# A change to a kernel

A Trainium2 kernel in Tile for eight cores. Each change is traced through the code before it is run; then its result is given, and at the end why.

## The inputs

From the reference program:

~~~python
kernel_name = 'mk_adj_ffn_d1_adj_r2_55d0ba'
~~~

The reference program's inputs, by name, type and shape, before any split over the cores:

~~~text
x: bfloat16 [4096, 256]
adj: bfloat16 [4096, 4096]
L0_gnn_W: bfloat16 [256, 256]
L0_gnn_b: bfloat16 [256]
L0_ffn_W_fc1: bfloat16 [512, 256]
L0_ffn_b_fc1: bfloat16 [512]
L0_ffn_W_in: bfloat16 [2048, 512]
L0_ffn_conv_w: bfloat16 [1024, 4]
L0_ffn_conv_b: bfloat16 [1024]
L0_ffn_W_xproj: bfloat16 [64, 1024]
L0_ffn_W_dt: bfloat16 [1024, 32]
L0_ffn_b_dt: bfloat16 [1024]
L0_ffn_A_log: bfloat16 [1024, 16]
L0_ffn_D: bfloat16 [1024]
L0_ffn_W_out: bfloat16 [512, 1024]
L0_ffn_W_fc2: bfloat16 [256, 512]
L0_ffn_b_fc2: bfloat16 [256]
~~~

## The kernel

This version passes the check below. Parts that the changes do not touch are left out, as marked.

~~~python
from concourse import mybir, bass
F32 = mybir.dt.float32
BF = mybir.dt.bfloat16
ALU = mybir.AluOpType
AF = mybir.ActivationFunctionType
ET = mybir.EngineType
# ... lines 7 to 13 stand in the diff
        "L0_ffn_conv_w": (AX, None),
        "L0_ffn_conv_b": (AX,),
        "L0_ffn_W_xproj": (None, AX),
        "L0_ffn_W_dt": (AX, None),
        "L0_ffn_b_dt": (AX,),
        "L0_ffn_A_log": (AX, None),
        "L0_ffn_D": (AX,),
    }
class Buf:
    def __init__(self, tag):
        self.tag, self.users, self.held = tag, [], False
class Node:
    def __init__(self, flex, opts, fn, deps, pos, acq, rel, dma, lat, grp):
        self.flex = flex
        self.opts, self.fn, self.deps, self.pos = opts, fn, deps, pos
        self.acq, self.rel, self.dma, self.lat, self.grp = acq, rel, dma, lat, grp
        self.start = self.end = self.done = None
        self.eng = None
class Sched:
# ... lines 33 to 35 left out
    def add(self, eng, cost, fn, deps=(), pos=0.0, acq=(), rel=(), dma=0, lat=0, grp=None, coll=False, behind=None, after=0):
        opts = eng if isinstance(eng, dict) else {eng: cost}
        n = Node(isinstance(eng, dict), opts, fn, [d for d in deps if d is not None], pos, list(acq), list(rel), dma, lat, grp)
        n.coll, n.behind, n.after = coll, behind, after
# ... lines 40 to 43 left out
    def run(self):
# ... lines 45 to 57 left out
        while pend:
# ... lines 59 to 115 left out
            if pend:
                if not events:
                    raise RuntimeError("no schedule: %s %s %s %s" % (used, lock, [(b.tag, [(u.fn.__code__.co_firstlineno, u.pos, u.done) for u in b.users]) for b in relq if b.tag == "m"], [(m.pos, m.fn.__code__.co_firstlineno, m.opts, [b.tag for b in m.acq]) for m in pend[:8]]))
# ... lines 119 to 121 left out
    def fits(self, n, used):
        need = {}
        for b in n.acq:
            need[b.tag] = need.get(b.tag, 0) + 1
        return not any(used[k] + v > self.caps[k] for k, v in need.items())
def kernel(tc, ins, outs):
# ... lines 128 to 130 left out
    Wg, bg = ins["L0_gnn_W"], ins["L0_gnn_b"]
    Wfc1, bfc1 = ins["L0_ffn_W_fc1"], ins["L0_ffn_b_fc1"]
    Win = ins["L0_ffn_W_in"]
    cw, cb_ = ins["L0_ffn_conv_w"], ins["L0_ffn_conv_b"]
    Wx, Wdt, bdt = ins["L0_ffn_W_xproj"], ins["L0_ffn_W_dt"], ins["L0_ffn_b_dt"]
# ... lines 136 to 142 stand in the diff
    add = sd.add
    with tc.sbuf_pool(name="sb", bufs=1) as sb, tc.psum_pool(name="ps", bufs=1) as ps, \
            tc.tile_pool(name="dr", bufs=1, space=bass.MemoryType.DRAM) as dr:
        def mt(shape, dt=F32, name="m"):
            return ps.tile(shape, dt, name=name, tag="m", bufs=CAP["m"])
        def wt(tag, shape, dt=BF, name=None):
            return sb.tile(shape, dt, name=name or tag, tag=tag, bufs=CAP[tag])
        def ct(name, shape, dt=F32):
            return sb.tile(shape, dt, name=name)
        idn = ct("idn", [128, 128], BF)
        nc.gpsimd.memset(idn[:], 0.0)
        nc.gpsimd.affine_select(out=idn[:], in_=idn[:], compare_op=ALU.not_equal, fill=1.0,
                                base=0, pattern=[[-1, 128]], channel_multiplier=1)
        ones = ct("ones", [128, 1], BF)
        nc.vector.memset(ones[:], 1.0)
        onesr = ct("onesr", [1, H], BF)
# ... lines 159 to 179 left out
        dgw = ct("dgw", [128, 4, 128], BF)
        dgD = ct("dgD", [128, 128], BF)
        cbt = ct("cbt", [128, 1])
        WxT = ct("WxT", [128, 64], BF)
        Wd = ct("Wd", [128, 128], BF)
        bdr = ct("bdr", [1, 128], BF)
        Aneg = ct("Aneg", [128, 16])
        Wo = ct("Wo", [128, 8, 256], BF)
        hl = ct("hl", [128, 16])
        mv = ct("mv", [128, NG, 2])
        lnv = ct("lnv", [128, NG])
        lrs = ct("lrs", [128, NG])
        lsum = ct("lsum", [128, NG])
        cwn = ct("cwn", [128, 4], BF)
        cbn = ct("cbn", [128, 1], BF)
        dpn = ct("dpn", [128, 1], BF)
        wxn = ct("wxn", [64, 128], BF)
        wdn = ct("wdn", [128, 32], BF)
        aln = ct("aln", [128, 16], BF)
        bf1 = ct("bf1", [128, 4], BF)
        cwf = ct("cwf", [128, 4])
# ... lines 201 to 209 stand in the diff
            def op():
                o = mk()
                st["o"] = o
                st["cm"] = tc.collective(replica_groups=RG, shared_outs=[o[part]], sems=1)
                st["cc"] = st["cm"].__enter__()
            def trig():
                cc, o = st["cc"], st["o"]
                (sem,) = cc.sems
                inc = cc.remote_dma_broadcast_einops(o[part], src()[part], remote_sem=sem, **kw)
                cc.wait_inc(sem, inc, acquire=[o[part]])
                st["cm"].__exit__(None, None, None)
                R[key] = o
                R["trig", key] = cc.last_trigger
            cb = Buf("c")
            a = add("G", 60, op, list(opn_deps), pos, acq=list(acq) + [cb], dma=1, lat=300, after=900)
            n = add("G", 60, trig, list(deps) + [a], pos, rel=list(rel) + [cb], dma=nbytes, lat=500, coll=True)
# ... lines 226 to 228 left out
        def load(q, fn, nbytes, pos, deps=(), acq=(), k=1):
            return add(q, 460 * k, fn, deps, pos, acq=acq, dma=nbytes, lat=1300)
        LD = []
        def qload(o, i):
            d = nc.sync.dma_start(out=o, in_=i)
            if len(LD) > 1:
                tc.add_manual_dep(d.ins, LD[-2].ins.name, mybir.DependencyInfo(
                    mybir.DependencyClass.Sync, mybir.DependencyReason.DATA), reason="short DMA queue")
            LD.append(d)
        def qadd(fn, deps, pos, nbytes, acq=(), rel=(), **kw):
            q = Buf("dq")
            return add("S", 460, fn, deps, pos, acq=list(acq) + [q], rel=list(rel) + [q], dma=nbytes, lat=1300, **kw)
# ... lines 241 to 250 left out
                def f(g=g, hh=hh):
                    t = R["an", g, hh] = wt("bc", [128, 2048], name="an")
                    nc.sync.dma_start(out=t[:], in_=rows(adj, g, slice(hh * 2048, hh * 2048 + 2048), pid))
# ... lines 254 to 256 left out
            def f(g=g):
                nc.sync.dma_start(out=xs[:, 8 * g:8 * g + 8, :],
                                  in_=x[1024 * g:1024 * g + 1024, :].rearrange("(p r) f -> p r f", r=8))
            ld_xs.append(load("S", f, 512 << 10, -97))
        stn = []
        for g in range(NG):
            def f(g=g):
                st = sb.tile([128, 6], F32, name="st", tag="st", bufs=2)
                nc.vector.bn_stats(st[:], xo[:, g, :])
                nc.vector.bn_aggr(mv[:, g, :], st[:])
# ... lines 267 to 271 left out
        for g in range(NG):
            for q in range(4):
                mb = Buf("m")
# ... lines 275 to 281 left out
                def f2(e, g=g, q=q):
# ... lines 283 to 292 left out
        def cp(e, o, i):
            if e == "A":
                nc.scalar.copy(o, i)
            else:
                ENG[e].tensor_copy(o, i)
        n1 = add("A", 220, lambda: nc.scalar.activation(lrs[:], R["rs"][:], AF.Ln, bias=onef[:]), rsn[-1:], -95, rel=[rsb])
        n_ds = add("A", 220, lambda: nc.scalar.activation(dself[:], lrs[:], AF.Exp, scale=-0.5), [n1], -94)
        n2 = add("V", 80, lambda: nc.vector.tensor_tensor(lsum[:], lnv[:], lrs[:], ALU.add), [n1, lnv_n], -95)
        n3 = add("A", 220, lambda: nc.scalar.activation(sc[:, :, 0], lsum[:], AF.Exp, scale=-0.5), [n2], -95)
        n4 = add("V", 80, lambda: nc.vector.scalar_tensor_tensor(sc[:, :, 1], mv[:, :, 0], -1.0, sc[:, :, 0],
                                                                 ALU.mult, ALU.mult), [n3], -95)
# ... lines 304 to 306 left out
        def wload(key, shape, mk, nbytes, deps, tag="bc", q=False):
# ... lines 308 to 320 left out
            def f():
                for o, i in pairs:
                    nc.sync.dma_start(out=o, in_=i)
            return load("S", f, nbytes, wpos, deps, k=len(pairs))
        l_wg = wload("wgn", [128, 2, 256], lambda t: [(t[:], Wg[:, :].rearrange("(a p) f -> p a f", p=128))], 131072, [n_sc])
        l_bg = cload([(bgb[:], bg[None, :].to_broadcast([128, 256]))], 65536, [n_sc])
# ... lines 327 to 331 left out
        l_s2 = cload([(wxn[:], Wx[:, :]), (wdn[:], Wdt[:, :]), (aln[:], Alog[:, :]), (bdr[:], bdt[None, :]),
# ... lines 333 to 335 left out
            def f(e, b=b):
                s0, s1 = scall[:, b % 8, b // 8, 0:1], scall[:, b % 8, b // 8, 1:2]
                if e == "A":
                    nc.scalar.activation(xs[:, b, :], xs[:, b, :], AF.Identity, bias=s1, scale=s0)
                else:
                    ENG[e].tensor_scalar(xs[:, b, :], xs[:, b, :], s0, s1, ALU.mult, ALU.add)
            xsn.append(add({"V": 260, "A": 493, "G": 540}, 0, f, [n_sc, ld_xs[b // 8]], -80 + .01 * b))
        xson = [add({"V": 260}, 0, lambda e, g=g: ENG[e].tensor_scalar(
            xso[:, g, :], xo[:, g, :], sc[:, g, 0:1], sc[:, g, 1:2], ALU.mult, ALU.add), [n4], -93 + g) for g in range(NG)]
        def pe_ev(mmcost, mm, evcosts, ev, deps, pos, rel=(), acq2=(), rel2=()):
            b = Buf("m")
            a = add("T", mmcost, mm, deps, pos, acq=[b], rel=rel)
            return add(evcosts, 0, ev, [a], pos, rel=[b] + list(rel2), acq=acq2)
        def f():
            tw = R["tw"] = mt([128, 2, 2, 128], BF, name="tw")
            for a in range(2):
                for k in range(2):
                    nc.tensor.transpose(tw[:, k, a, :], R["wgn"][:, a, k * 128:(k + 1) * 128], idn[:])
        n_wg = pe_ev(260, f, {"V": 330, "A": 600}, lambda e: cp(e, WgT[:].rearrange("p k (a o) -> p k a o", a=2), R["tw"][:]),
                     [l_wg], -78, rel=[nb["wgn"]])
        def f():
            tw = R["tw2"] = mt([128, 4, 2, 128], BF, name="tw2")
            for uz in range(2):
                for m in range(4):
                    nc.tensor.transpose(tw[:, m, uz, :], R["wu_n"][:, uz, m * 128:(m + 1) * 128], idn[:])
# ... lines 361 to 364 left out
        n_wi = pe_ev(560, f, {"V": 640, "A": 920}, evw, [l_wu], -77, rel=[nb["wu_n"]],
                     acq2=[wTb])
        def f():
            wps = R["wps"] = mt([128, 2, 256], F32, name="wps")
            for k in range(2):
                for m in range(4):
                    nc.tensor.matmul(wps[:, k, :], lhsT=R["fc1n"][:, m, k * 128:(k + 1) * 128],
                                     rhs=R["winT"][:, m, :, :].rearrange("p a b -> p (a b)"), start=(m == 0), stop=(m == 3))
        n_uz = pe_ev(1000, f, {"V": 600, "A": 600}, lambda e: cp(e, Wuz[:], R["wps"][:]), [n_wi, l_f1], -76, rel=[nb["fc1n"], wTb])
        def f():
            bps = R["bps"] = mt([128, 2], F32, name="bps")
            for uz in range(2):
                for m in range(4):
                    nc.tensor.matmul(bps[:, uz:uz + 1], lhsT=R["winT"][:, m, uz, :], rhs=bf1[:, m:m + 1],
                                     start=(m == 0), stop=(m == 3))
        n_buz = pe_ev(250, f, {"V": 100, "A": 220}, lambda e: cp(e, buz[:], R["bps"][:]), [n_wi, l_s1], -76, rel=[wTb])
        def f():
            nc.vector.tensor_copy(cwf[:], cwn[:])
            for k in range(4):
                nc.vector.tensor_scalar(dgw[:, k, :], idn[:], cwf[:, k:k + 1], None, ALU.mult)
            nc.vector.tensor_copy(cbt[:], cbn[:])
        n_cw = add("V", 800, f, [l_s1], -75)
        def f():
            nc.vector.tensor_copy(dpf[:], dpn[:])
            nc.vector.tensor_scalar(dgD[:], idn[:], dpf[:], None, ALU.mult)
        n_dp = add("V", 350, f, [l_s2], -74)
        def f():
            t3 = R["tw3"] = mt([128, 64], BF, name="tw3")
            nc.tensor.transpose(t3[:], wxn[:], idn[0:64, 0:64])
        n_wx = pe_ev(100, f, {"V": 150, "A": 300}, lambda e: cp(e, WxT[:], R["tw3"][:]), [l_s2], -74)
        def f():
            t4 = R["tw4"] = mt([32, 128], BF, name="tw4")
            nc.tensor.transpose(t4[:], wdn[:], idn[:])
        def f2(e):
            cp(e, Wd[0:32, :], R["tw4"][:])
            cp(e, Wd[64:96, :], R["tw4"][:])
        n_wd = pe_ev(100, f, {"V": 300}, f2, [l_s2], -73)
        n_ae = add("A", 220, lambda: nc.scalar.activation(aex[:], aln[:], AF.Exp), [l_s2], -73)
        n_an = add("V", 80, lambda: nc.vector.tensor_scalar(Aneg[:], aex[:], -1.0, None, ALU.mult), [n_ae], -73)
        f2b = Buf("bc")
        n_wo = []
        def outw(gate):
# ... lines 407 to 411 left out
            l_wo = [wload(("won", j), [128, 4, 512], lambda t, j=j: [(t[:], Wout[:, j * 512:(j + 1) * 512].rearrange(
                "(a p) c -> p a c", p=128))], 524288, [gate], q=True) for j in range(2)]
            def f():
                tw = R["tw5"] = mt([128, 4, 2, 128], BF, name="tw5")
                for a in range(2):
                    for m in range(4):
                        nc.tensor.transpose(tw[:, m, a, :], R["fc2n"][:, a, m * 128:(m + 1) * 128], idn[:])
            def ev2(e):
                R["f2T"] = wt("bc", [128, 4, 256], name="wld")
                cp(e, R["f2T"][:], R["tw5"][:].rearrange("p m a o -> p m (a o)"))
            n_f2 = pe_ev(560, f, {"A": 920}, ev2, [l_f2], 0.2, rel=[nb["fc2n"]], acq2=[f2b])
            for cpr in range(4):
                def f(cpr=cpr):
                    wop = R["wop", cpr] = mt([128, 2, 256], F32, name="wop")
                    for j in range(2):
                        for m in range(4):
                            cl = (cpr % 2) * 256 + j * 128
                            nc.tensor.matmul(wop[:, j, :], lhsT=R["won", cpr // 2][:, m, cl:cl + 128],
                                             rhs=R["f2T"][:, m, :], start=(m == 0), stop=(m == 3))
                n_wo.append(pe_ev(1000, f, {"A": 600},
# ... lines 432 to 448 stand in the diff
                for k in range(2):
                    def f(k=k, q=q):
                        if k == 0 and q == 0:
                            R["gs", c] = ps.tile([128, 2, RW], F32, name="gs", tag="g", bufs=1)
                        gs = R["gs", c]
                        for jb in range(q * 8, q * 8 + 8):
                            nc.tensor.matmul(gs[:, k, :], lhsT=xs[:, jb, k * 128:(k + 1) * 128],
                                             rhs=adjT[:, gr, jb, sl], start=(jb == 0 and k == 0), stop=False,
                                             skip_group_check=True)
                        if q == 3:
                            nc.tensor.matmul(gs[:, k, :], lhsT=xso[sl, gr, k * 128:(k + 1) * 128], rhs=idn[sl, sl],
                                             start=False, stop=True, skip_group_check=True)
                    prev = add("T", 500, f, [prev] + xsn[q * 8:q * 8 + 8] + ([xson[gr]] if q == 3 else []) +
                               [evac[gr, q]], p0 + .0001 * (k + 2 * q), acq=[gb] if k == 0 and q == 0 else [])
            p = p0 + .001
            gstb, mb = Buf("gst"), Buf("m")
            def f():
                R["gst", c] = wt("gst", [128, 2, RW])
                nc.scalar.copy(R["gst", c][:], R["gs", c][:])
            n = add("A", 270, f, [prev], p, acq=[gstb], rel=[gb])
            def f():
                xp = R["xp", c] = mt([128, 256], F32, name="xp")
                for k in range(2):
# ... lines 472 to 491 stand in the diff
                nc.scalar.activation(rstd[sl], rstd[sl], AF.Exp, scale=-0.5)
            n5 = add("A", 450, f, [n], p)
            xnb, mb2, xtb = Buf("xn"), Buf("m"), Buf("xt")
            def f():
                xn = R["xn", c] = wt("xn", [128, 256])
                nc.vector.tensor_scalar(xn[sl], R["x1", c][sl], R["m2", c][sl, 0:1], R["rstd", c][sl], ALU.subtract, ALU.mult)
            n = add("V", 320, f, [n5], p, acq=[xnb], rel=[x1buf])
            def f():
                xtp = R["xtp", c] = mt([128, 2, RW], BF, name="xtp")
                for k in range(2):
                    nc.tensor.transpose(xtp[:, k, :], R["xn", c][sl, k * 128:(k + 1) * 128], idn[sl, sl])
            n = add("T", 150, f, [n], p, acq=[mb2], rel=[xnb])
            def f():
                R["xt", c] = wt("xt", [128, 2, RW])
                nc.scalar.copy(R["xt", c][:], R["xtp", c][:])
            n = n_xt = add("A", 270, f, [n], p, acq=[xtb], rel=[mb2])
            evb = Buf("ev")
            nev = N["ev", c] = coll(("ev", c), lambda: wt("ev", [128, 8, 2, RW]), lambda: R["xt", c], [n], [n5], p,
                                    4096 * RW, acq=[evb], rel=[xtb], repeat="R p k t -> S p R k t")
            urb = B["ur", c] = Buf("ur")
            def f():
                ur = R["ur", c] = wt("ur", [128, 3 + T])
# ... lines 514 to 521 stand in the diff
            for h in range(nh_):
                mb = Buf("m")
                def f(h=h):
                    uu = R["uu", c, h] = mt([128, H], F32, name="uu")
                    for k in range(2):
                        nc.tensor.matmul(uu[:].rearrange("p (i r) -> p i r", r=8), lhsT=Wuz[:, k, 0:128],
                                         rhs=evh(h, k), start=(k == 0), stop=(k == 1))
                n = add("T", 500, f, [nev, n_uz], p, acq=[mb], rel=[evb])
                def f(h=h):
                    nc.scalar.activation(R["ur", c][:, 3 + h * H:3 + (h + 1) * H], R["uu", c, h][:], AF.Identity,
                                         bias=buz[:, 0:1])
                N["uu", c, h] = N["uul", c] = add("A", 580, f, [n, nh, n_buz], p, rel=[mb])
            usb, zsb, Pb = Buf("us"), Buf("zs"), Buf("P")
            B["us", c], B["zs", c] = usb, zsb
            g = ("silu", c)
            cvb = {}
            for h in range(nh_):
                cvb[h] = Buf("m")
                def f(h=h):
                    cv = R["cv", c, h] = mt([128, H], F32, name="cv")
                    for k in range(4):
                        nc.tensor.matmul(cv[:], lhsT=dgw[:, k, :], rhs=R["ur", c][:, h * H + k:h * H + k + H],
                                         start=(k == 0), stop=(k == 3))
                N["cv", c, h] = add("T", 960, f, [N["uu", c, i] for i in range(h + 1)] + [n_cw], p, acq=[cvb[h]], rel=[urb])
            def f():
                R["us", c], R["zs", c] = wt("us", [128, T]), wt("zs", [128, 8, RW])
                nc.scalar.preload_act_table_set("silu_and_others")
            nsw = add("A", 1290, f, [n_xt if c == 0 else N["uu", c, nh_ - 1]], p, grp=None if c == 0 else g,
                      acq=[usb, zsb])
            usn, zsn = [], []
            for h in range(nh_):
                def f(h=h):
                    nc.scalar.activation(R["us", c][:, h * H:(h + 1) * H], R["cv", c, h][:], AF.Silu, bias=cbt[:])
                usn.append(add("A", 580, f, [N["cv", c, h], nsw], p, rel=[cvb[h]], grp=g))
            N["us", c] = usn
            for h in range(nh_):
                mb = Buf("m")
                def f(h=h):
                    zz = R["zz", c, h] = mt([128, H], F32, name="zz")
                    for k in range(2):
                        nc.tensor.matmul(zz[:].rearrange("p (i r) -> p i r", r=8), lhsT=Wuz[:, k, 128:256],
                                         rhs=evh(h, k), start=(k == 0), stop=(k == 1))
                nz = add("T", 500, f, [nev, N["cv", c, nh_ - 1]], p + .0005 * (h + 1), acq=[mb], rel=[evb])
                def f(h=h):
# ... lines 566 to 605 stand in the diff
            hs = slice(64 * h, 64 * h + 64)
            us = slice(off, off + H)
            B["dl", ui], dub, dTb = Buf("dl"), Buf("du"), Buf("duT")
            B["duT", ui] = dTb
            mb, eb = Buf("m"), Buf("e")
            def f():
# ... lines 612 to 618 stand in the diff
            def f2():
                e = R["e", ui]
                nc.scalar.activation(e[:], e[:], AF.Exp, bias=c40[:], scale=-1.0)
            def f3():
                e = R["e", ui]
                nc.scalar.activation(e[:], e[:], AF.Ln, bias=onef[:])
            n = add("A", 571, f1, [n], p, acq=[eb])
            n = add("A", 613, f2, [n], p)
            n = add("A", 613, f3, [n], p)
            def f():
                R["dl", ui] = wt("dl", [128, H], F32)
                nc.vector.tensor_tensor(R["dl", ui][:], R["vp", ui][:], R["e", ui][:], ALU.max)
            n = N["dl", ui] = add("V", 610, f, [n], p, rel=[mb, eb], acq=[B["dl", ui]])
            def f(e):
                R["du", ui] = wt("du", [128, H])
                ENG[e].tensor_tensor(R["du", ui][:], R["dl", ui][:], R["us", c][:, us], ALU.mult)
            n = N["du", ui] = add({"V": 610} if ui == 0 else {"G": 1120}, 0, f, [n, N["us", c][h]], p,
                                  rel=[B["us", c], B["dl", ui]], acq=[dub])
            if ui == 0:
                B["du", 0] = dub
                N["duT", 0], N["dgl", 0] = n, []
                return
            def f():
                t = R["dTp", ui] = mt([128, 4, 128], BF, name="dTp")
                for m in range(4):
                    nc.tensor.transpose(t[:, m, :], R["du", ui][:, 128 * m:128 * m + 128], idn[:])
            def f2(e):
                R["duT", ui] = wt("duT", [128, 4, 128])
                cp(e, R["duT", ui][:], R["dTp", ui][:])
            N["duT", ui] = pe_ev(300, f, {"A": 480}, f2, [n], p, rel=[dub], acq2=[dTb])
            BTb, dgb = Buf("BT"), Buf("dg")
            B["dg", ui] = dgb
            def f():
                t = R["BTp", ui] = mt([128, 4, 64], BF, name="BTp")
                for m in range(4):
                    nc.tensor.transpose(t[:, m, :], R["S", c][hs, 128 * m:128 * m + 128], idn[hs, hs])
# ... lines 655 to 679 stand in the diff
            def load_c(g):
                b = B["Ct", ui, g] = Buf("bc")
                def f():
                    t = R["Ct", ui, g] = wt("bc", [128, 4, T], name="Ct")
                    qload(t[:], R["bcd", c][None, 16 + 4 * g:20 + 4 * g, off:off + T].to_broadcast([128, 4, T]))
                N["Ct", ui, g] = qadd(f, [N["bcd", c, off // H],
                                                   N.get(("scan", ui + (4 * g - 5) // 16, (4 * g - 5) % 16))],
                                     p0 + (4 * g - 5) * dp, 1024 * T, acq=[b])
            for s in range(16):
# ... lines 689 to 691 left out
                ab, bb, hb, pb = Buf("at"), Buf("b"), Buf("ht"), Buf("pt")
                def f(s=s):
                    at = R["at", ui, s] = wt("at", [128, T], F32)
                    nc.scalar.activation(at[:], R["dl", ui][:], AF.Exp, scale=Aneg[:, s:s + 1])
                na = add("A", 615, f, [N["dl", ui], n_an], p0 + (s - 2) * dp, behind=N.get("exp"), acq=[ab],
                         rel=[B["dl", ui]])
                N["exp"] = na
                if ui == 0:
                    if j == 0:
# ... lines 701 to 707 stand in the diff
                    def fb(e, s=s, g=g, j=j):
                        b = R["b", ui, s] = wt("bt", [128, T])
                        ENG[e].tensor_tensor(b[:], R["du", 0][:], R["Bt", g][:, j, :], ALU.mult)
# ... lines 711 to 718 stand in the diff
                else:
                    nb_ = add("T", 280, f, [N["duT", ui]] + N["dgl", ui], p0 + (s - 1) * dp, behind=N.get("mul"),
                              acq=[bb], rel=[B["duT", ui], B["dg", ui]])
                N["mul"] = nb_
                def f(s=s):
                    ht = R["ht", ui, s] = wt("ht", [128, T])
                    init = 0.0 if ui == 0 else hl[:, s:s + 1]
                    nc.vector.tensor_tensor_scan(ht[:], R["at", ui, s][:], R["b", ui, s][:], init, ALU.mult, ALU.add)
                ns = add("V", 1120 if ui == 0 else 1180, f, [na, nb_, N.get(("hl", ui - 1, s))], p0 + s * dp,
                         behind=N.get("scan"), acq=[hb], rel=[ab, bb])
                N["scan", ui, s] = N["scan"] = ns
                if not final:
                    def f(s=s):
                        nc.scalar.copy(hl[:, s:s + 1], R["ht", ui, s][:, T - 1:T])
                    N["hl", ui, s] = add("A", 190, f, [ns], p0 + (s + 1) * dp, rel=[hb])
                def f(e, s=s, g=g, j=j):
                    pt = R["pt", ui, s] = wt("pt", [128, T])
                    ENG[e].tensor_tensor(pt[:], R["ht", ui, s][:], R["Ct", ui, g][:, j, :], ALU.mult)
                vc = {"V": 338}
                nm = add(vc if final and s > 13 else {**vc, "G": 1107}, 0, f, [ns, N["Ct", ui, g]],
                         p0 + (s + 1) * dp, acq=[pb], rel=[hb, B["Ct", ui, g]])
                def f(s=s):
                    if s == 0:
                        R["y", ui] = ps.tile([128, T], F32, name="y", tag="y", bufs=2)
                    nc.tensor.matmul(R["y", ui][:], lhsT=idn[:], rhs=R["pt", ui, s][:], start=(s == 0), stop=False)
                N["dbg", ui, s] = [na, nb_, ns, nm] + ([N["hl", ui, s]] if not final else [])
                ny = add("T", 240, f, [nm] + N.get(("y", ui), [])[:1], p0 + (s + 1.5) * dp, acq=[yb] if s == 0 else [], rel=[pb])
                N["y", ui] = N.get(("y", ui), []) + [ny]
            def f():
# ... lines 748 to 760 stand in the diff
            if not final:
                ysb = Buf("ys")
                def f():
                    R["ys", ui] = wt("ys", [128, 8, 64])
                    nc.scalar.copy(R["ys", ui][:], yv())
                n = add("A", 190 + 850 * k, f, [n], -11 + c, rel=[yb], acq=[ysb])
# ... lines 767 to 781 stand in the diff
                     acq=[yrb], rel=[B["yg", og]], rearrange="R p S t -> S p R t")
            mb, obb, oab = Buf("m"), Buf("ob"), Buf("bc")
            def f():
                op = R["op", og] = mt([128, 256], F32, name="op")
                for r in range(8):
                    nc.tensor.matmul(op[sl], lhsT=R["yr", og][:, r, :], rhs=Wo[:, r, :], start=(r == 0), stop=False)
                nc.tensor.matmul(op[sl], lhsT=onesr[:, 0:RW], rhs=bf2r[:], start=False, stop=True)
# ... lines 789 to 814 stand in the diff
        with tc.manual_schedule(engines={ET.PE, ET.Activation, ET.DVE, ET.Pool, ET.SP}):
            for n in order:
                if n.flex:
                    n.fn(n.eng)
                else:
                    n.fn()
~~~

## The check

Each version is built for the chip and then run in the instruction-level simulator with its race detector on. The run must end, and the outputs must be finite and agree with the reference within bounds. A version can fail by a data race, a semaphore race, a deadlock, NaN or inf, wrong values, a read of memory that it has not written, or a refusal by the build. The simulator fills memory that was never written with NaN and refuses most reads of bytes that still belong to an earlier tile. Tile gives a tile its slot at its first write; tiles of one tag take their slots in the order in which the code first writes them, while other ready work may be reordered; a deadlock over slots is found when the kernel is built.

## Change 1, to the kernel above

~~~diff
--- before.py
+++ after.py
@@ -7,7 +7,8 @@
 AX = ("core_a", "core_b", "hbm")
 RG = [list(range(8))]
 NG = 4
-SPLIT = (0, 3)
+HALVES = (0,)
+OUTS = (1, 1, 1, 2)
 H = 512
 def input_shard_spec():
     return {
@@ -136,7 +137,7 @@
     Alog, Dp = ins["L0_ffn_A_log"], ins["L0_ffn_D"]
     Wout, Wfc2, bfc2 = ins["L0_ffn_W_out"], ins["L0_ffn_W_fc2"], ins["L0_ffn_b_fc2"]
     ENG = {"V": nc.vector, "G": nc.gpsimd}
-    CAP = {"m": 3, "g": 1, "y": 2, "b": 2, "bc": 6, "at": 6, "ht": 5, "pt": 4, "bt": 2, "dl": 2, "du": 2, "duT": 2, "BT": 2, "dg": 2,
+    CAP = {"m": 3, "g": 1, "y": 2, "b": 2, "bc": 9, "at": 6, "ht": 5, "pt": 4, "bt": 2, "dl": 2, "du": 2, "duT": 2, "BT": 2, "dg": 2,
            "ur": 2, "us": 3, "zs": 3, "ev": 2, "G": 1, "P": 1, "S": 2, "e": 1, "x1": 4, "gst": 1, "gt": 1, "xn": 1, "xt": 1,
            "yg": 2, "ys": 1, "yr": 1, "ob": 1, "c": 1, "dq": 2}
     sd = Sched(CAP)
@@ -201,9 +202,9 @@
         dpf = ct("dpf", [128, 1])
         aex = ct("aex", [128, 16])
         nc.vector.memset(Wd[:], 0.0)
-        dgt = [ct(f"dgt{k}", [128, 4, 128, 16], BF) for k in range(2)]
+        dgt = [ct(f"dgt{k}", [128, 4, 64, 16], BF) for k in range(2)]
         nc.gpsimd.memset(dgt[0][:, 0], 0.0)
-        dgd = dr.tile([128, 4, 128, 16], BF, name="dgd")
+        dgd = dr.tile([128, 4, 64, 16], BF, name="dgd")
         R, N = {}, {}
         def coll(key, mk, src, deps, opn_deps, pos, nbytes, acq=(), rel=(), part=slice(0, 128), **kw):
             st = {}
@@ -432,17 +433,8 @@
                                   lambda e, cpr=cpr: cp(e, Wo[:, cpr * 2:cpr * 2 + 2, :], R["wop", cpr][:]),
                                   [n_f2, l_wo[cpr // 2]], 0.2 + cpr * .05, rel=[nb["won", cpr // 2], f2b]))
         B = {}
-        OG = {}
-        CH = []
-        for g in range(NG):
-            for k in range(2 if g in SPLIT else 1):
-                OG[len(CH)] = ("og", g, k if g + 1 == NG else 0)
-                CH.append((g, 64 * k, 64 if g in SPLIT else 128))
         def prep(c, p0, gate=None):
-            gr, pr, RW = CH[c]
-            T = 8 * RW
-            nh_ = T // H
-            sl = slice(pr, pr + RW)
+            gr, pr, RW, T, nh_, sl = c, 0, 128, 1024, 2, slice(0, 128)
             gb = Buf("g")
             prev = gate
             for q in range(4):
@@ -472,20 +464,17 @@
                     nc.tensor.matmul(xp[sl, :], lhsT=R["gst", c][:, k, :], rhs=WgT[:, k, :], start=(k == 0), stop=(k == 1))
             n = add("T", 260, f, [n, n_wg], p, acq=[mb], rel=[gstb])
             gtb, x1buf = Buf("gt"), Buf("x1")
-            og, ogf = OG[c], OG[c] not in B
-            x1buf = B[og] = B.get(og) or Buf("x1")
+            x1buf = B["x1", c] = Buf("x1")
             def f():
                 t = wt("gt", [128, 256], F32)
                 nc.vector.scalar_tensor_tensor(t[sl], R["xp", c][sl, :], dself[sl, gr:gr + 1], bgb[sl], ALU.mult, ALU.add)
-                if ogf:
-                    R["x1", og] = wt("x1", [128, 256], F32)
-                x1 = R["x1", c] = R["x1", og]
+                x1 = R["x1", c] = wt("x1", [128, 256], F32)
                 nc.vector.scalar_tensor_tensor(x1[sl], t[sl], 0.0, xo[sl, gr, :], ALU.max, ALU.add)
                 st = sb.tile([128, 6], F32, name="st2", tag="st", bufs=2)
                 nc.vector.bn_stats(st[sl], x1[sl])
                 m2 = R["m2", c] = sb.tile([128, 2], F32, name="m2", bufs=2)
                 nc.vector.bn_aggr(m2[sl], st[sl])
-            n = N["x1", c] = add("V", 1400, f, [n, n_ds, l_bg], p, acq=[gtb] + ([x1buf] if ogf else []), rel=[mb, gtb])
+            n = N["x1", c] = add("V", 1400, f, [n, n_ds, l_bg], p, acq=[gtb, x1buf], rel=[mb, gtb])
             def f():
                 rstd = R["rstd", c] = sb.tile([128, 1], F32, name="rstd", bufs=2)
                 nc.scalar.activation(rstd[sl], R["m2", c][sl, 1:2], AF.Ln, bias=epst[sl])
@@ -514,8 +503,7 @@
                 if c == 0:
                     nc.gpsimd.memset(ur[:, 0:3], 0.0)
                 else:
-                    pT = 8 * CH[c - 1][2]
-                    nc.gpsimd.tensor_copy(ur[:, 0:3], R["ur", c - 1][:, pT:pT + 3])
+                    nc.gpsimd.tensor_copy(ur[:, 0:3], R["ur", c - 1][:, T:T + 3])
             nh = add("G", 130, f, [N.get(("uul", c - 1))], p, acq=[urb], rel=[B["ur", c - 1]] if c else [])
             def evh(h, k):
                 return R["ev", c][:, :, k, 64 * h:64 * h + 64].rearrange("p r i -> p i r")
@@ -566,40 +554,57 @@
                     nc.scalar.activation(R["zs", c][:, :, 64 * h:64 * h + 64].rearrange("p r i -> p i r"),
                                          R["zz", c, h][:].rearrange("p (i r) -> p i r", r=8), AF.Silu, bias=buz[:, 1:2])
                 zsn.append(add("A", 580, f, [nz, nsw], p + .0005, rel=[mb], grp=g))
-            mb = Buf("m")
-            KP = 64 * nh_
-            def f():
-                xp = R["xpj", c] = mt([128, H], F32, name="xpj")
-                for h in range(nh_):
-                    nc.tensor.matmul(xp[64 * h:64 * h + 64, :], lhsT=WxT[:], rhs=R["us", c][:, h * H:(h + 1) * H],
-                                     start=True, stop=True)
-            n = add("T", 240 * nh_, f, usn + [n_wx], p, acq=[mb], rel=[usb])
-            def f(e):
-                R["P", c] = wt("P", [128, H])
-                cp(e, R["P", c][0:KP], R["xpj", c][0:KP])
-            n = add({"V": 600} if c < 1 else {"A": 580}, 0, f, [n], p, acq=[Pb], rel=[mb], grp=None if c < 1 else g)
-            add("A", 1290, lambda: nc.scalar.preload_act_table_set("natural_log_exp_and_others"), usn + zsn + [n], p, grp=g)
-            Gb = Buf("G")
-            nG = coll(("G", c), lambda: wt("G", [128, 8, H]), lambda: R["P", c], [n], [usn[0]], p, 524288 * nh_,
-                      acq=[Gb], rel=[Pb], part=slice(0, KP), repeat="R p t -> S p R t")
-            mb, Sb = Buf("m"), Buf("S")
+            nx = 2 if c in HALVES else 1
+            KP = 128 // nx
+            Gb, Sb = Buf("G"), Buf("S")
             B["S", c] = Sb
-            def f():
-                sp = R["sp", c] = mt([128, H], F32, name="sp")
-                for r in range(8):
-                    nc.tensor.matmul(sp[0:KP], lhsT=idn[0:KP, 0:KP], rhs=R["G", c][0:KP, r, :], start=(r == 0), stop=(r == 7))
-            n = add("T", 2600, f, [nG], p, acq=[mb], rel=[Gb])
-            def f():
-                R["S", c] = wt("S", [128, H])
-                nc.scalar.copy(R["S", c][0:KP], R["sp", c][0:KP])
-            N["S", c] = n = add("A", 580, f, [n], p, acq=[Sb], rel=[mb])
-            for h in range(nh_):
-                def f(h=h):
-                    if h == 0:
-                        R["bcd", c] = dr.tile([32, T], BF, name=f"bcd{c}")
-                    r0 = 0 if c == 0 else 16
-                    nc.sync.dma_start(out=R["bcd", c][r0:32, h * H:(h + 1) * H], in_=R["S", c][64 * h + 32 + r0:64 * h + 64, :])
-                N["bcd", c, h] = add("S", 460, f, [n], p, rel=[Sb], dma=16384, lat=1300)
+            nP = []
+            for q in range(nx):
+                mb, hh = Buf("m"), range(q * 2 // nx, (q + 1) * 2 // nx)
+                qs = slice(KP * q, KP * q + KP)
+                def f(q=q, hh=hh):
+                    xp = R["xpj", c, q] = mt([128, H], F32, name="xpj")
+                    for h in hh:
+                        nc.tensor.matmul(xp[64 * h:64 * h + 64, :], lhsT=WxT[:], rhs=R["us", c][:, h * H:(h + 1) * H],
+                                         start=True, stop=True)
+                n = add("T", 240 * len(hh), f, [usn[h] for h in hh] + [n_wx], p + q * .0001, acq=[mb], rel=[usb])
+                def f(e, q=q, qs=qs):
+                    if q == 0:
+                        R["P", c] = wt("P", [128, H])
+                    cp(e, R["P", c][qs], R["xpj", c, q][qs])
+                nP.append(add({"V": 600} if c < 1 else {"A": 580}, 0, f, [n] + nP, p + q * .0001, acq=[Pb] if q == 0 else [],
+                              rel=[mb], grp=None if c < 1 else g))
+            add("A", 1290, lambda: nc.scalar.preload_act_table_set("natural_log_exp_and_others"),
+                usn + zsn + ([] if c < 1 else nP), p, grp=g)
+            N["S", c] = []
+            for q in range(nx):
+                qs = slice(KP * q, KP * q + KP)
+                def mkG(q=q):
+                    if q == 0:
+                        R["Gt", c] = wt("G", [128, 8, H])
+                    return R["Gt", c]
+                nG = coll(("G", c, q), mkG, lambda: R["P", c], [nP[q]], [usn[0]] if q == 0 else [N["G", c, q - 1]], p + q * .0001,
+                          524288 * 2 // nx, acq=[Gb] if q == 0 else [], rel=[Pb], part=qs, repeat="R p t -> S p R t")
+                mb = Buf("m")
+                def f(q=q, qs=qs):
+                    sp = R["sp", c, q] = mt([128, H], F32, name="sp")
+                    for r in range(8):
+                        nc.tensor.matmul(sp[qs], lhsT=idn[qs, qs], rhs=R["Gt", c][qs, r, :], start=(r == 0), stop=(r == 7))
+                n = add("T", 2600, f, [nG], p + q * .0001, acq=[mb], rel=[Gb])
+                def f(q=q, qs=qs):
+                    if q == 0:
+                        R["S", c] = wt("S", [128, H])
+                    nc.scalar.copy(R["S", c][qs], R["sp", c, q][qs])
+                n = add("A", 580, f, [n], p + q * .0001, acq=[Sb] if q == 0 else [], rel=[mb])
+                for h in range(q * 2 // nx, (q + 1) * 2 // nx):
+                    N["S", c].append(n)
+                    def f(h=h):
+                        if h == 0:
+                            R["bcd", c] = dr.tile([32, T], BF, name=f"bcd{c}")
+                        r0 = 16 if c or h else 0
+                        nc.sync.dma_start(out=R["bcd", c][r0:32, h * H:(h + 1) * H],
+                                          in_=R["S", c][64 * h + 32 + r0:64 * h + 64, :])
+                    N["bcd", c, h] = add("S", 460, f, [n], p, rel=[Sb], dma=16384, lat=1300)
         def delta(ui, p):
             c, off = U[ui]
             h = off // H
@@ -612,7 +617,7 @@
                 vp = R["vp", ui] = mt([128, H], F32, name="vp")
                 nc.tensor.matmul(vp[:], lhsT=Wd[hs, :], rhs=R["S", c][hs, :], start=True, stop=False)
                 nc.tensor.matmul(vp[:], lhsT=bdr[:], rhs=onesr[:], start=False, stop=True)
-            n = add("T", 500, f, [N["S", c], n_wd], p, acq=[mb], rel=[B["S", c]])
+            n = add("T", 500, f, [N["S", c][h], n_wd], p, acq=[mb], rel=[B["S", c]])
             def f1():
                 e = R["e", ui] = wt("e", [128, H], F32)
                 nc.scalar.activation(e[:], R["vp", ui][:], AF.Relu, bias=c40[:], scale=-1.0)
@@ -655,25 +660,27 @@
             def f2(e):
                 R["BT", ui] = wt("BT", [128, 4, 16])
                 cp(e, R["BT", ui][:], R["BTp", ui][:, :, 32:48])
-            n = pe_ev(240, f, {"A": 250}, f2, [N["S", c]], p, rel=[B["S", c]],
+            n = pe_ev(240, f, {"A": 250}, f2, [N["S", c][h]], p, rel=[B["S", c]],
                       acq2=[BTb])
-            def f():
-                t = dgd[:]
-                st = [x[0] for x in t.ap]
-                nc.sync.dma_start(out=bass.AP(t.tensor, t.offset, [[st[0] + st[2], 128], [st[1], 4], [1, 16]]),
-                                  in_=R["BT", ui][:])
-            n = add("S", 460, f, [n] + N["zf"] + N.get("dgl", []), p, dma=524288, lat=1300, rel=[BTb])
+            wd = []
+            for k in range(2):
+                def f(k=k):
+                    t = dgd[:]
+                    st = [x[0] for x in t.ap]
+                    nc.sync.dma_start(out=bass.AP(t.tensor, t.offset + 64 * k * st[0],
+                                                  [[st[0] + st[2], 64], [st[1], 4], [1, 16]]),
+                                      in_=R["BT", ui][64 * k:64 * k + 64])
+                wd.append(add("S", 460, f, [n] + N["zf"] + N.get("dgl", []), p, dma=262144, lat=1300, rel=[BTb]))
             N["dgl"] = []
-            for m in range(4):
+            for m in range(2):
                 def f(m=m):
-                    qload(dgt[ui % 2][:, m], dgd[:, m])
-                N["dgl"].append(qadd(f, [n, N.get(("scan", ui - 1, 2 * m - 1))], p, 524288,
+                    qload(dgt[ui % 2][:, 2 * m:2 * m + 2], dgd[:, 2 * m:2 * m + 2])
+                N["dgl"].append(qadd(f, wd + [N.get(("scan", ui - 1, 2 * m - 1))], p, 524288,
                                     acq=[dgb] if m == 0 else [], behind=N["dgl"][-1] if m else None))
             N["dgl", ui] = N["dgl"]
         def scan(ui, p0, dp):
             c, off = U[ui]
             T = H
-            RW = CH[c][2]
             k = 0.5
             yb = Buf("y")
             final = ui + 1 == len(U)
@@ -701,7 +708,7 @@
                         btb = B["Bt", g] = Buf("bc")
                         def f(g=g):
                             t = R["Bt", g] = wt("bc", [128, 4, T], name="Bt")
-                            qload(t[:], R["bcd", c][None, 4 * g:4 * g + 4, :].to_broadcast([128, 4, T]))
+                            qload(t[:], R["bcd", c][None, 4 * g:4 * g + 4, 0:T].to_broadcast([128, 4, T]))
                         N["Bt", g] = qadd(f, [N["bcd", c, 0], N.get(("scan", 0, 4 * g - 5))],
                                          p0 + (4 * g - 6) * dp, 1024 * T, acq=[btb])
                     bb = Buf("bt")
@@ -711,8 +718,10 @@
                 def f(s=s):
                     b = R["b", ui, s] = ps.tile([128, T], F32, name="b", tag="b", bufs=2)
                     for m in range(4):
-                        nc.tensor.matmul(b[:, 128 * m:128 * m + 128], lhsT=R["duT", ui][:, m, :],
-                                         rhs=dgt[ui % 2][:, m, :, s], start=True, stop=True)
+                        for k in range(2):
+                            ks, o = slice(64 * k, 64 * k + 64), 128 * m + 64 * k
+                            nc.tensor.matmul(b[:, o:o + 64], lhsT=R["duT", ui][ks, m, :],
+                                             rhs=dgt[ui % 2][ks, m, :, s], start=True, stop=True)
                 if ui == 0:
                     nb_ = add({"V": 338, "G": 1107}, 0, fb, [N["du", 0], N["Bt", g]], p0 + (s - 1) * dp, behind=N.get("mul"),
                               acq=[bb], rel=[B["du", 0], B["Bt", g]])
@@ -748,13 +757,13 @@
                 nc.tensor.matmul(R["y", ui][:], lhsT=dgD[:], rhs=R["us", c][:, off:off + H], start=False, stop=True)
             n = add("T", 240, f, N["y", ui] + [n_dp], -11 + c, rel=[B["us", c]])
             n_fin = n
-            og, oc, o0 = OG[c], [i for i in range(len(CH)) if OG[i] == OG[c]], pos[c] - int(pos[c])
-            first = c == oc[0] and off == 0
+            op = c, off // H if OUTS[c] == 2 else 0
+            first = off == 0 or OUTS[c] == 2
             if first:
-                B["yg", og] = Buf("yg")
-            RO = RW * len(oc)
+                B["yg", op] = Buf("yg")
+            RO = 128 // OUTS[c]
             i0, i1 = off // 8, (off + T) // 8
-            w0 = i0 + (RW if c != oc[0] else 0)
+            w0 = i0 % RO
             w1 = w0 + i1 - i0
             yv = lambda: R["y", ui][:].rearrange("p (i r) -> p r i", r=8)
             src = yv
@@ -767,15 +776,14 @@
                 src = lambda: R["ys", ui][:]
             def f(e):
                 if first:
-                    R["yg", og] = wt("yg", [128, 8, RO])
-                ENG[e].tensor_tensor(R["yg", og][:, :, w0:w1], src(), R["zs", c][:, :, i0:i1], ALU.mult)
+                    R["yg", op] = wt("yg", [128, 8, RO])
+                ENG[e].tensor_tensor(R["yg", op][:, :, w0:w1], src(), R["zs", c][:, :, i0:i1], ALU.mult)
             N["yg", ui] = add({"V": 60 + 1080 * k} if final else {"V": 70 + 535 * k, "G": 140 + 1933 * k}, 0, f, [n],
-                              -11 + c, rel=[yb if final else ysb, B["zs", c]], acq=[B["yg", og]] if first else [])
-            if c == oc[-1] and off + T == 8 * RW:
-                outp(og, RO, CH[oc[0]], -10 + c, [N["yg", i] for i in range(len(U)) if U[i][0] in oc], n_fin,
-                     [N["x1", i] for i in oc])
-        def outp(og, RW, ch, p, deps, early, x1n):
-            gr, pr, _ = ch
+                              -11 + c, rel=[yb if final else ysb, B["zs", c]], acq=[B["yg", op]] if first else [])
+            if OUTS[c] == 2 or off:
+                outp(op, RO, -10 + c, [N["yg", i] for i in range(len(U)) if U[i][0] == c and (OUTS[c] == 1 or i == ui)], n_fin)
+        def outp(og, RW, p, deps, early):
+            gr, pr = og[0], RW * og[1]
             sl = slice(pr, pr + RW)
             yrb = Buf("yr")
             n = coll(("yr", og), lambda: wt("yr", [128, 8, RW]), lambda: R["yg", og], deps, [early], p, 2048 * RW,
@@ -789,26 +797,24 @@
             n_op = add("T", 1100, f, [n] + n_wo, p, acq=[mb], rel=[yrb])
             def f():
                 R["ob", og] = wt("ob", [128, 256])
-                nc.vector.tensor_tensor(R["ob", og][sl], R["op", og][sl], R["x1", og][sl], ALU.add)
-            n2 = add("V", 340, f, [n_op, *x1n], p, acq=[obb], rel=[mb, B[og]])
+                nc.vector.tensor_tensor(R["ob", og][sl], R["op", og][sl], R["x1", gr][sl], ALU.add)
+            n2 = add("V", 340, f, [n_op], p, acq=[obb], rel=[mb, B["x1", gr]])
             n3 = coll(("oa", og), lambda: wt("bc", [128, 8, 256], name="oa"), lambda: R["ob", og], [n2], [n], p, 4096 * RW,
                       acq=[oab], rel=[obb], part=sl, repeat="R p f -> S p R f")
             t0 = 1024 * gr + (512 if pr else 0)
             def f():
                 nc.sync.dma_start(out=out[t0:t0 + 8 * RW, :].rearrange("(p r) f -> p r f", r=8), in_=R["oa", og][sl])
             add("S", 460, f, [n3], p, dma=4096 * RW, lat=1300, rel=[oab])
-        U = [(c, off) for c, ch in enumerate(CH) for off in range(0, 8 * ch[2], H)]
+        U = [(c, off) for c in range(NG) for off in (0, H)]
         prep(0, -60)
-        N["zf"] = [qadd(lambda m=m: qload(dgd[:, m], dgt[0][:, 0]), [N["G", 0]], -30 + m, 524288) for m in range(4)]
-        outw(N["S", 0])
+        N["zf"] = [qadd(lambda m=m: qload(dgd[:, 2 * m:2 * m + 2], dgt[0][:, 0:1].to_broadcast([128, 2, 64, 16])), [l_s2],
+                        -30 + m, 524288) for m in range(2)]
+        outw(N["S", 0][1])
         delta(0, -40)
-        pos = [(1024 * g + 8 * p) / 1024 for g, p, _ in CH]
-        AHEAD = {0: [1, 2], 2: [3], 3: [4, 5]}
         for ui, (c, off) in enumerate(U):
-            if off == 0:
-                for c2 in AHEAD.get(c, ()):
-                    prep(c2, -20 + c2, gate=N["us", c2 - 1][0] if c2 > 1 else N["ev", 0])
-            scan(ui, pos[c] + off / 1024, 1 / 32)
+            if off == 0 and c + 1 < NG:
+                prep(c + 1, -19 + c, gate=N["us", c][0])
+            scan(ui, c + off / 1024, 1 / 32)
             if ui + 1 < len(U):
                 delta(ui + 1, -19.5 + U[ui + 1][0])
         order = sd.run()
~~~

### Trace

1. Hunks in order.
 - Constants: `SPLIT` goes; `HALVES = (0,)` and `OUTS = (1, 1, 1, 2)` come.
 - `CAP`: tag `bc` goes from 6 to 9 slots.
 - `dgt` (two SBUF tiles) and `dgd` (DRAM) shrink from `[128, 4, 128, 16]` to `[128, 4, 64, 16]`.
 - `prep`: every chunk is 128 rows (T=1024); `x1` is keyed by chunk; the `ur` tail uses T.
 - Projection, G collective and S: split in two 64-partition halves for chunk 0; `N["S", c]` becomes a list.
 - `delta`: waits on `N["S", c][h]`; two diagonal DMA writes; two `dgt` loads.
 - `scan`: the `Bt` load is sliced to `0:T`; each `b` block is built by two 64-row matmuls.
 - Output: keys `op`, widths `RO`, and `outp` with fewer arguments.
 - Driver: `zf` becomes two broadcast stores; one chunk of look-ahead.

2. Space. A `bc` slot holds `[128, 2048]` BF, 4096 bytes per partition, so three more add 12288. Each `dgt` falls from 16384 to 8192 bytes, and the pair saves 16384. Other SBUF tags keep their sizes. The sum falls by 4096 bytes.

3. Are names of the old scheme still read? In the printed lines `CH`, `OG`, `pos` and `AHEAD` disappear with their uses. `x1buf` is still assigned before `rel=[x1buf]`. `outp` reads `R["x1", gr]`, written as `R["x1", c]` with `gr = c`. `x1n` is dropped, but `n_op` follows yr, yg, scan, us and ev, and ev descends from the x1 node of that chunk. The write precedes the read.

4. Chunk 0 halves. For q=0, `hh` is range(0,1) and `qs` is 0:64; for q=1, range(1,2) and 64:128. Each `xpj` is a separate `m` tile, written on exactly the rows that `cp(e, R["P", c][qs], R["xpj", c, q][qs])` reads. `P` is made at q=0, and `[n] + nP` orders q=1 behind it. For c≥1, nx=1 and KP=128, so all rows are covered.

5. Could q=1 use `R["Gt", c]` before it exists? Its opening node waits on `N["G", c, q - 1]`. The end of `coll` is left out; the old `zf` read `N["G", 0]` where no printed line set it, consistent with the helper storing its key. q=1 then opens after q=0's trigger. `S` is allocated by q=0, and q=1 takes its matmul from the later collective; capacity `c` of 1 keeps the two collectives apart.

6. `bcd` for c=0: h=0 stores rows 0:32 of columns 0:512, and h=1 stores rows 16:32 of columns 512:1024. Rows 0:16 of the second half stay unwritten. Are they read? `Bt` now takes `4 * g:4 * g + 4, 0:T` with T=512, and `Ct` starts at row 16. The slice closes it.

7. Diagonal layout. Strides of `dgd` are 4096, 1024, 16, 1. For k=0, partition i goes to i·4112, which is row i, column i. For k=1 the offset 64·4096 gives row 64+i, column i. The last one is row 127, column 63, within bounds. The two DMAs touch disjoint rows. Both are in `wd`, on which each load depends, and `wd` depends on `N["zf"]`. `zf` covers m 0:2 and 2:4 from the zeroed `dgt[0][:, 0:1]`; a broadcast source is allowed to repeat.

8. `b` arithmetic. For m=0: k=0 contracts partitions 0:64 into columns 0:64; k=1 contracts 64:128 into 64:128. For m=3, k=1 the columns are 448:512. Operands start on the same partitions, and off-diagonal halves were zero before, so the values agree. Every column is written once with `start=True`; a later clear of the bits harms nothing because nothing accumulates.

9. Which banks and array rows do these use? `R["b", ui, s]` is `[128, T]` F32 with T=512: 2048 bytes, exactly one bank, all four quadrants. `R["duT", ui][ks, m, :]` starts at partition 0 for k=0 and 64 for k=1, with K=64. Per the Trainium skill's TensorE page the row position comes from the operands' start partition. So the eight matmuls alternate between row tiles 0 and 64, of the same shape, back to back, into one bank and the same quadrants.

10. Does something order them? Both are TensorE instructions writing disjoint columns of one tile; no semaphore or other engine stands between. The Trainium skill's PSUM page says different row tiles may not access one bank at the same time, that software must synchronise them, and that two such writes in one tiling mode raise a collision with no arbitration; disjoint columns do not help. Tile gives TensorE pairs only queue order, which it does not offer as sufficient across row tiles. In-order start and end on the queue leaves the streams overlapping by nearly all their length. Removed was one K=128 matmul per block, which used the full array and could not meet itself. The suspicion holds for every unit with ui≥1 and every s.

11. A counterweight: `vp` in the passing kernel writes one bank from `Wd[hs, :]` at rows 64:128 and then from `bdr[:]` at row 0. Those have K=64 and K=1, not equal-sized tiles, and they form one accumulation group. The Trainium skill's collision measurement concerns row tiles of one tiling mode, so this does not clear step 9; it does lower confidence that every row-tile pair is reported. The split G path uses row tile 64 too, but in a separate `sp` bank.

12. Outputs. For c=3, op is (3,0) or (3,1), RO=64, and `w0 = i0 % RO` gives 0 for both. `out` rows start at 3072 and 3584 with 64 partitions of `oa[sl]`. For c<3, w0 is 0 then 64, filling 128 columns. The final multiply reads PSUM on the Vector engine only, which is legal.

13. Look-ahead: `prep(c + 1)` comes before `delta(ui + 1)` needs its S and before its scan. The body of `run` is left out, so whether a schedule is found is not shown; no cycle appears in the printed dependencies.

14. Weighing. Sizes, names, collectives and layouts close. The open fault is the pair of row tiles at 0 and 64 writing one `b` bank with nothing between them, met first in unit 1. The forecast is a PSUM bank conflict between those matmuls, with doubt left by `vp`.

Verdict before the run: it fails with a data race (chance of passing: 38 in 100).

### Result

The version failed with a data race.

~~~text
concourse.bass_interp.WorkerRaceCondition: Worker process crashed during simulation: 1 (exit code 1), 5 (exit code 1), 6 (exit code 1), 7 (exit code 1), 8 (exit code 1)
Worker 1 raised bass_rust.PsumBankConflict: PSUM bank conflict (core 0): PE WRITE(b_1291) and the earlier PE WRITE(b_1291) both use PSUM bank 6, partitions 0-31, and nothing orders them: the earlier instruction is PE instruction #1244 and engine PE is only synchronized with PE instructions through #1204. PSUM collision: two Tensor Engine matmuls from different row tiles (stationary operands at SBUF partitions 0 and 64, tiling mode 64x128) write the same PSUM bank quadrant (partitions 0-127 and 0-127) without ordering. The PE array runs different row tiles of one tiling mode concurrently; on tr [cut]
Prior Instruction I-1292 :  PE Matmult wait:S[DMAHW3_88]>=96 out=[dt.float32@b_1291_set:[[512, 128], [1, 64]]] in=[dt.bfloat16@dgt1_158_set:[[4096, 64], [16, 64]], dt.bfloat16@duT_979_set:[[512, 64], [1, 128]]] start_tensor_calc=True stop_tensor_calc=True tile_size=(64, 128) tile_position=(0, 0) ldweights=False  layer=timed_kernel
Current Instruction I-1293 :  PE Matmult out=[dt.float32@b_1291_set+64:[[512, 128], [1, 64]]] in=[dt.bfloat16@dgt1_158_set+262144:[[4096, 64], [16, 64]], dt.bfloat16@duT_979_set+32768:[[512, 64], [1, 128]]] start_tensor_calc=True stop_tensor_calc=True tile_size=(64, 128) tile_position=(64, 0) ldweights=False  layer=timed_kernel
Prior Instruction Traceback:
File "kernel.py", line 826, in kernel
n.fn()
File "kernel.py", line 723, in f
nc.tensor.matmul(b[:, o:o + 64], lhsT=R["duT", ui][ks, m, :],
~~~

## Trying a fix

Steps 9 and 10 found it: `b_1291`, bank 6, is written by I-1292 at `tile_position=(0, 0)` and I-1293 at `(64, 0)`. All banks are taken, so a repair needs one full-height row tile: K=128, with `duT` zero in the half each block excludes.

~~~diff
--- before.py
+++ after.py
@@ -205,4 +205,7 @@
         dgt = [ct(f"dgt{k}", [128, 4, 64, 16], BF) for k in range(2)]
         nc.gpsimd.memset(dgt[0][:, 0], 0.0)
+        duz = [ct(f"duz{k}", [128, 2, 4, 128], BF) for k in range(2)]
+        for k in range(2):
+            nc.vector.memset(duz[k][:], 0.0)
         dgd = dr.tile([128, 4, 64, 16], BF, name="dgd")
         R, N = {}, {}
@@ -649,6 +652,8 @@
                     nc.tensor.transpose(t[:, m, :], R["du", ui][:, 128 * m:128 * m + 128], idn[:])
             def f2(e):
-                R["duT", ui] = wt("duT", [128, 4, 128])
-                cp(e, R["duT", ui][:], R["dTp", ui][:])
+                R["duT", ui] = duz[ui % 2]
+                for k in range(2):
+                    ks = slice(64 * k, 64 * k + 64)
+                    cp(e, R["duT", ui][ks, k], R["dTp", ui][ks])
             N["duT", ui] = pe_ev(300, f, {"A": 480}, f2, [n], p, rel=[dub], acq2=[dTb])
             BTb, dgb = Buf("BT"), Buf("dg")
@@ -720,7 +725,7 @@
                     for m in range(4):
                         for k in range(2):
-                            ks, o = slice(64 * k, 64 * k + 64), 128 * m + 64 * k
-                            nc.tensor.matmul(b[:, o:o + 64], lhsT=R["duT", ui][ks, m, :],
-                                             rhs=dgt[ui % 2][ks, m, :, s], start=True, stop=True)
+                            o = 128 * m + 64 * k
+                            nc.tensor.matmul(b[:, o:o + 64], lhsT=R["duT", ui][:, k, m, :],
+                                             rhs=dgt[ui % 2][:, m, :, s], start=True, stop=True)
                 if ui == 0:
                     nb_ = add({"V": 338, "G": 1107}, 0, fb, [N["du", 0], N["Bt", g]], p0 + (s - 1) * dp, behind=N.get("mul"),
~~~

All eight matmuls of a block use the full 128 rows, so no second row tile exists. The zero half removes the other diagonal, and the halved `dgd` and `dgt` stay. The two `duz` tiles take 4096 bytes and replace 2048 of `duT`, within the 4096 freed. Their reuse by `ui % 2` rests on the `duT` cap of 2 and the multiply order. A hidden fault in the split collectives is the main remaining risk. Chance of passing: 76 in 100.

The patched version passed the check.

The patched version passed, and by its code no two row tiles now meet in a `b` tile. It was not run on a chip. The patch cures the fault: every matmul of a block starts at partition 0 with K=128, and the halved `dgd` and `dgt` stay. It gives up the 64-row contraction and 2048 of the 4096 bytes per partition freed. The sentence above that a repair "needs one full-height row tile" says too much: the rule also allows both row tiles in one bank when a semaphore wait orders their matmuls. That the reuse of `duz` is safe in order rests partly on the left-out body of `run`.

## Why change 1 failed

The rule stands in the message and in the Trainium skill's PSUM page: matmuls of different row tiles of one tiling mode may not write one bank and quadrant unordered, and queue order does not separate them. Before the change each block was one 128-row matmul, so every write to a `b` tile came from the same row tile.

A chip is harmed too: the skill page reports error 1004 at four or more fp32 columns per matmul, and these write 64.

The trace in hindsight. Step 9 decided it, with step 10 supplying the rule.

Step 11 is incomplete where it places `Wd[hs, :]` "at rows 64:128": that holds only for h=1, and for h=0 the slice is `0:64`. The sizes it gives, K=64 and K=1, hold for both. Its claim that the measurement concerns one tiling mode holds, and the message uses the same words.

The runs settle the doubt of step 14: the `b` pair is reported, while the `vp` matmuls stand unchanged in the starting kernel and in the patched version, and both passed. Steps 5 and 13 leaned on the unseen end of `coll` and body of `run`; the patched version ran to its end, so a schedule was found and `R["Gt", c]` existed when it was used.

To carry over. When a contraction is split into partition ranges, check whether matmuls of one tiling mode whose stationary operands start at different row positions write the same PSUM bank and quadrant with only queue order between them; disjoint columns do not separate them.
